# Moving two of the ten layer-1 residual subtractions per tile from the Vector engine to GpSimd, through a new SBUF buffer of products

A Trainium2 kernel in raw Bass, reviewed for correctness before it was run.

## The reference

~~~python
import numpy as np
import jax
import jax.numpy as jnp
def _softmax(x, axis=-1):
    return jax.nn.softmax(x, axis=axis)
def _gelu(x):
    return jax.nn.gelu(x, approximate=True)
def _silu(x):
    return jax.nn.silu(x)
def _sigmoid(x):
    return jax.nn.sigmoid(x)
def _layernorm(x, axis=-1, eps=1e-05):
    m = jnp.mean(x, axis=axis, keepdims=True)
    v = jnp.var(x, axis=axis, keepdims=True)
    return (x - m) / jnp.sqrt(v + eps)
def _scatter_add(tgt, idx, src, axis=0):
    return tgt.at[idx].add(src)
def _segment_sum(src, seg, n):
    return jax.ops.segment_sum(src, seg, n)
kernel_name = 'mk_dlrm_tower_d1_rec_r8_d70751'
def setup_inputs(seed: int=0):
    np.random.seed(seed)
    _w = jnp.asarray
    def _rec_inputs():
        import jax
        import jax.numpy as jnp
        _tk = jax.random.key(seed)
        dense_ctx = jax.random.normal(jax.random.fold_in(_tk, 190), (1024, 16), jnp.float32)
        ids = jnp.stack([jax.random.randint(jax.random.fold_in(_tk, 200 + f), (1024,), 0, v, jnp.int32) for f, v in enumerate([1250, 12500, 125000, 1000, 125000, 1250, 125000, 1250, 125000, 1000, 125000, 1250, 125000, 125000, 1250, 1250, 125000, 1000, 125000, 1000, 12500, 1000, 1000, 125000, 1250, 125000, 125000, 12500, 1250, 1000, 1250, 125000, 125000, 1250, 1250, 1000, 12500, 12500, 1250])], axis=1)
        tbl_0 = 0.05 * jax.random.normal(jax.random.fold_in(_tk, 500 + 0), (1250, 16), jnp.float32)
        tbl_1 = 0.05 * jax.random.normal(jax.random.fold_in(_tk, 500 + 1), (12500, 16), jnp.float32)
        tbl_2 = 0.05 * jax.random.normal(jax.random.fold_in(_tk, 500 + 2), (125000, 16), jnp.float32)
        tbl_3 = 0.05 * jax.random.normal(jax.random.fold_in(_tk, 500 + 3), (1000, 16), jnp.float32)
        tbl_4 = 0.05 * jax.random.normal(jax.random.fold_in(_tk, 500 + 4), (125000, 16), jnp.float32)
        tbl_5 = 0.05 * jax.random.normal(jax.random.fold_in(_tk, 500 + 5), (1250, 16), jnp.float32)
        tbl_6 = 0.05 * jax.random.normal(jax.random.fold_in(_tk, 500 + 6), (125000, 16), jnp.float32)
        tbl_7 = 0.05 * jax.random.normal(jax.random.fold_in(_tk, 500 + 7), (1250, 16), jnp.float32)
        tbl_8 = 0.05 * jax.random.normal(jax.random.fold_in(_tk, 500 + 8), (125000, 16), jnp.float32)
        tbl_9 = 0.05 * jax.random.normal(jax.random.fold_in(_tk, 500 + 9), (1000, 16), jnp.float32)
        tbl_10 = 0.05 * jax.random.normal(jax.random.fold_in(_tk, 500 + 10), (125000, 16), jnp.float32)
        tbl_11 = 0.05 * jax.random.normal(jax.random.fold_in(_tk, 500 + 11), (1250, 16), jnp.float32)
        tbl_12 = 0.05 * jax.random.normal(jax.random.fold_in(_tk, 500 + 12), (125000, 16), jnp.float32)
        tbl_13 = 0.05 * jax.random.normal(jax.random.fold_in(_tk, 500 + 13), (125000, 16), jnp.float32)
        tbl_14 = 0.05 * jax.random.normal(jax.random.fold_in(_tk, 500 + 14), (1250, 16), jnp.float32)
        tbl_15 = 0.05 * jax.random.normal(jax.random.fold_in(_tk, 500 + 15), (1250, 16), jnp.float32)
        tbl_16 = 0.05 * jax.random.normal(jax.random.fold_in(_tk, 500 + 16), (125000, 16), jnp.float32)
        tbl_17 = 0.05 * jax.random.normal(jax.random.fold_in(_tk, 500 + 17), (1000, 16), jnp.float32)
        tbl_18 = 0.05 * jax.random.normal(jax.random.fold_in(_tk, 500 + 18), (125000, 16), jnp.float32)
        tbl_19 = 0.05 * jax.random.normal(jax.random.fold_in(_tk, 500 + 19), (1000, 16), jnp.float32)
        tbl_20 = 0.05 * jax.random.normal(jax.random.fold_in(_tk, 500 + 20), (12500, 16), jnp.float32)
        tbl_21 = 0.05 * jax.random.normal(jax.random.fold_in(_tk, 500 + 21), (1000, 16), jnp.float32)
        tbl_22 = 0.05 * jax.random.normal(jax.random.fold_in(_tk, 500 + 22), (1000, 16), jnp.float32)
        tbl_23 = 0.05 * jax.random.normal(jax.random.fold_in(_tk, 500 + 23), (125000, 16), jnp.float32)
        tbl_24 = 0.05 * jax.random.normal(jax.random.fold_in(_tk, 500 + 24), (1250, 16), jnp.float32)
        tbl_25 = 0.05 * jax.random.normal(jax.random.fold_in(_tk, 500 + 25), (125000, 16), jnp.float32)
        tbl_26 = 0.05 * jax.random.normal(jax.random.fold_in(_tk, 500 + 26), (125000, 16), jnp.float32)
        tbl_27 = 0.05 * jax.random.normal(jax.random.fold_in(_tk, 500 + 27), (12500, 16), jnp.float32)
        tbl_28 = 0.05 * jax.random.normal(jax.random.fold_in(_tk, 500 + 28), (1250, 16), jnp.float32)
        tbl_29 = 0.05 * jax.random.normal(jax.random.fold_in(_tk, 500 + 29), (1000, 16), jnp.float32)
        tbl_30 = 0.05 * jax.random.normal(jax.random.fold_in(_tk, 500 + 30), (1250, 16), jnp.float32)
        tbl_31 = 0.05 * jax.random.normal(jax.random.fold_in(_tk, 500 + 31), (125000, 16), jnp.float32)
        tbl_32 = 0.05 * jax.random.normal(jax.random.fold_in(_tk, 500 + 32), (125000, 16), jnp.float32)
        tbl_33 = 0.05 * jax.random.normal(jax.random.fold_in(_tk, 500 + 33), (1250, 16), jnp.float32)
        tbl_34 = 0.05 * jax.random.normal(jax.random.fold_in(_tk, 500 + 34), (1250, 16), jnp.float32)
        tbl_35 = 0.05 * jax.random.normal(jax.random.fold_in(_tk, 500 + 35), (1000, 16), jnp.float32)
        tbl_36 = 0.05 * jax.random.normal(jax.random.fold_in(_tk, 500 + 36), (12500, 16), jnp.float32)
        tbl_37 = 0.05 * jax.random.normal(jax.random.fold_in(_tk, 500 + 37), (12500, 16), jnp.float32)
        tbl_38 = 0.05 * jax.random.normal(jax.random.fold_in(_tk, 500 + 38), (1250, 16), jnp.float32)
        _rk = jax.random.fold_in(_tk, 7)
        W_top1 = 0.0693375 * jax.random.normal(jax.random.fold_in(_tk, 801), (208, 512), jnp.float32)
        W_top2 = 0.0441942 * jax.random.normal(jax.random.fold_in(_tk, 802), (512, 256), jnp.float32)
        W_top3 = 0.0625 * jax.random.normal(jax.random.fold_in(_tk, 803), (256, 1), jnp.float32)
        b_top1 = jnp.zeros((512,), jnp.float32)
        b_top2 = jnp.zeros((256,), jnp.float32)
        return (dense_ctx, ids, tbl_0, tbl_1, tbl_2, tbl_3, tbl_4, tbl_5, tbl_6, tbl_7, tbl_8, tbl_9, tbl_10, tbl_11, tbl_12, tbl_13, tbl_14, tbl_15, tbl_16, tbl_17, tbl_18, tbl_19, tbl_20, tbl_21, tbl_22, tbl_23, tbl_24, tbl_25, tbl_26, tbl_27, tbl_28, tbl_29, tbl_30, tbl_31, tbl_32, tbl_33, tbl_34, tbl_35, tbl_36, tbl_37, tbl_38, W_top1, b_top1, W_top2, b_top2, W_top3)
    dense_ctx, ids, tbl_0, tbl_1, tbl_2, tbl_3, tbl_4, tbl_5, tbl_6, tbl_7, tbl_8, tbl_9, tbl_10, tbl_11, tbl_12, tbl_13, tbl_14, tbl_15, tbl_16, tbl_17, tbl_18, tbl_19, tbl_20, tbl_21, tbl_22, tbl_23, tbl_24, tbl_25, tbl_26, tbl_27, tbl_28, tbl_29, tbl_30, tbl_31, tbl_32, tbl_33, tbl_34, tbl_35, tbl_36, tbl_37, tbl_38, W_top1, b_top1, W_top2, b_top2, W_top3 = _rec_inputs()
    def _L0_rec_setup():
        import jax, jax.numpy as jnp
        import numpy as np
        key = jax.random.key(seed)
        k1, k2, k3 = jax.random.split(key, 3)
        B, F0, D = (1024, 39, 16)
        L = 128
        hash_x = jax.random.normal(k1, (B, F0, D), dtype=jnp.float32)
        W0 = jax.random.normal(k2, (F0 * F0, L), dtype=jnp.float32) * 0.05
        W1 = jax.random.normal(k3, (F0 * (L // 2), L), dtype=jnp.float32) * 0.05
        return {'hash_x': hash_x, 'W0': W0, 'W1': W1}
    _L0_rec_all = _L0_rec_setup()
    _L0_rec_in = {k: v for k, v in _L0_rec_all.items() if k in ('W0', 'W1')}
    del _L0_rec_all
    return {'dense_ctx': dense_ctx, 'ids': ids, 'tbl_0': tbl_0, 'tbl_1': tbl_1, 'tbl_2': tbl_2, 'tbl_3': tbl_3, 'tbl_4': tbl_4, 'tbl_5': tbl_5, 'tbl_6': tbl_6, 'tbl_7': tbl_7, 'tbl_8': tbl_8, 'tbl_9': tbl_9, 'tbl_10': tbl_10, 'tbl_11': tbl_11, 'tbl_12': tbl_12, 'tbl_13': tbl_13, 'tbl_14': tbl_14, 'tbl_15': tbl_15, 'tbl_16': tbl_16, 'tbl_17': tbl_17, 'tbl_18': tbl_18, 'tbl_19': tbl_19, 'tbl_20': tbl_20, 'tbl_21': tbl_21, 'tbl_22': tbl_22, 'tbl_23': tbl_23, 'tbl_24': tbl_24, 'tbl_25': tbl_25, 'tbl_26': tbl_26, 'tbl_27': tbl_27, 'tbl_28': tbl_28, 'tbl_29': tbl_29, 'tbl_30': tbl_30, 'tbl_31': tbl_31, 'tbl_32': tbl_32, 'tbl_33': tbl_33, 'tbl_34': tbl_34, 'tbl_35': tbl_35, 'tbl_36': tbl_36, 'tbl_37': tbl_37, 'tbl_38': tbl_38, 'W_top1': W_top1, 'b_top1': b_top1, 'W_top2': W_top2, 'b_top2': b_top2, 'W_top3': W_top3, 'L0_rec_W0': _L0_rec_in['W0'], 'L0_rec_W1': _L0_rec_in['W1']}
def reference(dense_ctx, ids, tbl_0, tbl_1, tbl_2, tbl_3, tbl_4, tbl_5, tbl_6, tbl_7, tbl_8, tbl_9, tbl_10, tbl_11, tbl_12, tbl_13, tbl_14, tbl_15, tbl_16, tbl_17, tbl_18, tbl_19, tbl_20, tbl_21, tbl_22, tbl_23, tbl_24, tbl_25, tbl_26, tbl_27, tbl_28, tbl_29, tbl_30, tbl_31, tbl_32, tbl_33, tbl_34, tbl_35, tbl_36, tbl_37, tbl_38, W_top1, b_top1, W_top2, b_top2, W_top3, L0_rec_W0, L0_rec_W1):
    import jax
    import jax.numpy as jnp
    def _L0_rec_ref(hash_x, W0, W1):
        import jax, jax.numpy as jnp
        import numpy as np
        x0 = hash_x
        B, F0, D = x0.shape
        L = W0.shape[1]
        z0 = jnp.einsum('bid,bjd->bdij', x0, x0).reshape(B, D, F0 * F0)
        cur0 = jax.nn.relu(jnp.einsum('bdk,kl->bld', z0, W0))
        next_h, direct0 = jnp.split(cur0, 2, axis=1)
        Fk = next_h.shape[1]
        z1 = jnp.einsum('bid,bjd->bdij', x0, next_h).reshape(B, D, F0 * Fk)
        cur1 = jax.nn.relu(jnp.einsum('bdk,kl->bld', z1, W1))
        result = jnp.concatenate([direct0, cur1], axis=1)
        return jnp.sum(result, axis=-1)
    e = jnp.stack([tbl_0[ids[:, 0]], tbl_1[ids[:, 1]], tbl_2[ids[:, 2]], tbl_3[ids[:, 3]], tbl_4[ids[:, 4]], tbl_5[ids[:, 5]], tbl_6[ids[:, 6]], tbl_7[ids[:, 7]], tbl_8[ids[:, 8]], tbl_9[ids[:, 9]], tbl_10[ids[:, 10]], tbl_11[ids[:, 11]], tbl_12[ids[:, 12]], tbl_13[ids[:, 13]], tbl_14[ids[:, 14]], tbl_15[ids[:, 15]], tbl_16[ids[:, 16]], tbl_17[ids[:, 17]], tbl_18[ids[:, 18]], tbl_19[ids[:, 19]], tbl_20[ids[:, 20]], tbl_21[ids[:, 21]], tbl_22[ids[:, 22]], tbl_23[ids[:, 23]], tbl_24[ids[:, 24]], tbl_25[ids[:, 25]], tbl_26[ids[:, 26]], tbl_27[ids[:, 27]], tbl_28[ids[:, 28]], tbl_29[ids[:, 29]], tbl_30[ids[:, 30]], tbl_31[ids[:, 31]], tbl_32[ids[:, 32]], tbl_33[ids[:, 33]], tbl_34[ids[:, 34]], tbl_35[ids[:, 35]], tbl_36[ids[:, 36]], tbl_37[ids[:, 37]], tbl_38[ids[:, 38]]], axis=1)
    z = _L0_rec_ref(e, L0_rec_W0, L0_rec_W1)
    z = z.reshape(z.shape[0], -1)
    h = jnp.concatenate([z, dense_ctx], axis=1)
    h = jnp.maximum(h @ W_top1 + b_top1, 0.0)
    h = jnp.maximum(h @ W_top2 + b_top2, 0.0)
    y = h @ W_top3
    return y
_drawn_inputs = setup_inputs
def setup_inputs(seed=0):
    import zlib
    import numpy as np
    out = dict(_drawn_inputs(seed))
    spreads = {'b_top1': (0.0, 0.8), 'b_top2': (0.0, 0.449)}
    factors = {'tbl_0': 8.0,
     'tbl_1': 8.0,
     'tbl_2': 8.0,
     'tbl_3': 8.0,
     'tbl_4': 8.0,
     'tbl_5': 8.0,
     'tbl_6': 8.0,
     'tbl_7': 8.0,
     'tbl_8': 8.0,
     'tbl_9': 8.0,
     'tbl_10': 8.0,
     'tbl_11': 8.0,
     'tbl_12': 8.0,
     'tbl_13': 8.0,
     'tbl_14': 8.0,
     'tbl_15': 8.0,
     'tbl_16': 8.0,
     'tbl_17': 8.0,
     'tbl_18': 8.0,
     'tbl_19': 8.0,
     'tbl_20': 8.0,
     'tbl_21': 8.0,
     'tbl_22': 8.0,
     'tbl_23': 8.0,
     'tbl_24': 8.0,
     'tbl_25': 8.0,
     'tbl_26': 8.0,
     'tbl_27': 8.0,
     'tbl_28': 8.0,
     'tbl_29': 8.0,
     'tbl_30': 8.0,
     'tbl_31': 8.0,
     'tbl_32': 8.0,
     'tbl_33': 8.0,
     'tbl_34': 8.0,
     'tbl_35': 8.0,
     'tbl_36': 8.0,
     'tbl_37': 8.0,
     'tbl_38': 8.0,
     'L0_rec_W1': 8.0}
    for name, (base, spread) in spreads.items():
        noise = np.random.default_rng([zlib.crc32(name.encode()), seed]).standard_normal(out[name].shape)
        drawn = base * np.exp(spread * noise) if base else spread * noise
        out[name] = jnp.asarray(drawn.astype(out[name].dtype))
    for name, factor in factors.items():
        out[name] = (out[name] * factor).astype(out[name].dtype)
    return out
~~~

## The kernel before

This version passed the check below.

~~~python
from contextlib import ExitStack
import numpy as np
import concourse.bass as bass
from concourse import mybir
ALU = mybir.AluOpType
ACT = mybir.ActivationFunctionType
AX = mybir.AxisListType
F32 = mybir.dt.float32
F32R = mybir.dt.float32r
BF16 = mybir.dt.bfloat16
I32 = mybir.dt.int32
P = 128
BATCH, FIELDS, DIM, MAPS = 1024, 39, 16, 128
NEXT = MAPS // 2
DENSE, TOP1, TOP2 = 16, 512, 256
BLOCKS = BATCH // P
QUARTERS = 4
TILES = BLOCKS * QUARTERS
DT = DIM // QUARTERS
BANK = 512
COLS = DT * P
PAIR = 2
WIDE = PAIR * COLS
SHIFTS = FIELDS // 2 + 1
REP = 3
ROWS0 = REP * FIELDS
CH0 = -(-SHIFTS // REP)
CH1 = -(-FIELDS // 2)
PARTS = 3
SELS = CH0 + CH1
STEPS0 = -(-CH0 // PAIR)
STEPS1 = CH1 // PAIR
TILE_EVENTS = "110" * STEPS0 + "1T1"
AHEAD = {"1": 0, "0": 2, "T": 3}
RING = 4
LOOK = 4
HEAD_EVENTS = [("T", 0), ("T", 1)] + [("0", 0)] * STEPS0 + [("0", 1)] * STEPS0 + [("T", 2)] + [("-", None)] * LOOK
SLOTS = 3
NBUF = 7
NSQ = 4
LOW_LAG = 1
RELU_LAG = LOOK
SUM_LAG = RELU_LAG + 2
GATHER_FIRST, FIRST_TABLES = 21, 29
GATHER_REST = 13
SPLIT_AT = 16
def plan():
    events, done = [], {}
    def add(kind, tile):
        if tile is None or tile < TILES:
            n = done.get((kind, tile), 0)
            done[kind, tile] = n + 1
            events.append((kind, tile, PAIR * n))
    for kind, tile in HEAD_EVENTS:
        add(kind, tile)
    for t in range(TILES):
        for kind in TILE_EVENTS:
            add(kind, t + AHEAD[kind])
    return events
def pairs():
    a = -np.ones((ROWS0, CH0), np.int64)
    b = -np.ones((ROWS0, CH0), np.int64)
    for s in range(SHIFTS):
        for f in range(FIELDS):
            g = (f + s) % FIELDS
            a[s % REP * FIELDS + f, s // REP] = f * FIELDS + g
            if s:
                b[s % REP * FIELDS + f, s // REP] = g * FIELDS + f
    return a, b
def selections():
    sel = np.zeros((PARTS, FIELDS, SELS, P), np.float32)
    for s in range(SHIFTS):
        for f in range(FIELDS):
            for g in (f, (f + s) % FIELDS):
                sel[:, g, s // REP, s % REP * FIELDS + f] = 1
    for f in range(FIELDS):
        sel[:, f, CH0 + f // 2, f % 2 * NEXT:f % 2 * NEXT + NEXT] = 1
    return sel.reshape(PARTS * FIELDS, SELS, P)
def own_squares():
    fold = np.zeros((ROWS0, CH0, FIELDS), np.float32)
    for s in range(SHIFTS):
        for f in range(FIELDS):
            for g in {f, (f + s) % FIELDS}:
                fold[s % REP * FIELDS + f, s // REP, g] = -1 if s else 2
    return fold
def build(nc, ids, tables, sel_in, fold_in, w0a_in, w0b_in, w1_in, dense_in, top1_in, b1_in, top2_in, b2_in,
          top3_in, eye_in, out):
    events = plan()
    n_ev = len(events)
    head = len(HEAD_EVENTS)
    per_tile = len(TILE_EVENTS)
    per_block = QUARTERS * per_tile
    tile_at = [head + per_tile * t for t in range(TILES - max(AHEAD.values()))]
    KR = PARTS * FIELDS
    counted = {"fills": "T01", "steps": "01", "copies": "T", "steps0": "0", "steps1": "1"}
    upto = {}
    for name, kinds in counted.items():
        n, upto[name] = 0, []
        for kind, _, _ in events:
            n += kind in kinds
            upto[name].append(n)
    a_block = {name: to[tile_at[2 * QUARTERS]] - to[tile_at[QUARTERS]] for name, to in upto.items()}
    def through(name, e, i):
        return upto[name][e] + i * a_block[name]
    first, last = {}, {}
    for e, (kind, tile, c) in enumerate(events):
        first.setdefault((kind, tile), e)
        last[kind, tile] = e
    def buf(e):
        return (upto["steps"][e] - 1) % NBUF
    def sq(e):
        return (upto["steps0"][e] - 1) % NSQ
    def before(e, back, kinds, name):
        return max(x for x in range(e) if events[x][0] in kinds and upto[name][x] == upto[name][e] - back)
    with ExitStack() as ctx:
        def sb(name, shape, dt=F32):
            return ctx.enter_context(nc.sbuf_tensor(name, shape, dt))
        def sem(name):
            return ctx.enter_context(nc.semaphore(name))
        ids_now = sb("ids_now", [P, FIELDS], I32)
        rows = sb("rows", [P, FIELDS * DIM])
        rest = sb("rest", [P, DIM, FIELDS])
        parts = sb("parts", [P, DIM, PARTS, FIELDS], BF16)
        xparts = sb("xparts", [KR, RING, COLS], BF16)
        hid = sb("hid", [P, RING, COLS])
        maps = sb("maps", [P, 2, QUARTERS, COLS])
        squares = sb("squares", [P, NSQ, WIDE])
        zh = sb("zh", [P, NBUF, WIDE], F32R)
        zl = sb("zl", [P, NBUF, WIDE], F32R)
        wh = sb("wh", [P, SELS, MAPS], F32R)
        wl = sb("wl", [P, SELS, MAPS], F32R)
        sel = sb("sel", [KR, SELS, P], BF16)
        fold = sb("fold", [ROWS0, CH0, FIELDS])
        eye = sb("eye", [P, P], BF16)
        feat_c = sb("feat_c", [P, BATCH])
        feat_d = sb("feat_d", [P, BATCH])
        top1 = sb("top1", [P, 2, TOP1])
        top2 = sb("top2", [P, TOP1 // P, TOP2])
        top3 = sb("top3", [P, TOP2 // P])
        b1 = sb("b1", [P, TOP1 // P])
        b2 = sb("b2", [P, TOP2 // P])
        y_row = sb("y_row", [1, BATCH])
        stage_sel = sb("stage_sel", [KR, SELS * P])
        stage_w1 = squares[:].rearrange("p a c -> p (a c)")[:, 0:CH1 * MAPS]
        stage_w0a = squares[:].rearrange("p a c -> p (a c)")[0:ROWS0, CH1 * MAPS:SELS * MAPS]
        stage_w0b = maps[:].rearrange("p a q c -> p (a q c)")[0:ROWS0, 0:CH0 * MAPS]
        stage_eye = maps[:].rearrange("p a q c -> p (a q c)")[:, CH0 * MAPS:CH0 * MAPS + P]
        act1 = squares[:].rearrange("p a c -> p (a c)").rearrange("p (m n) -> p m n", m=TOP1 // P)
        act2 = maps[:].rearrange("p a q c -> p (a q c)")[:, 0:TOP2 // P * BATCH].rearrange("p (m n) -> p m n", m=TOP2 // P)
        psum = ctx.enter_context(nc.psum_tensor("psum", [P, 8, BANK], F32))
        slot = [psum[:, PAIR * s:PAIR * s + PAIR, :] for s in range(SLOTS)]
        acc = [psum[:, SLOTS * PAIR + s, :] for s in range(2)]
        ids_loaded = sem("ids_loaded")
        w_loaded = sem("w_loaded")
        sel_loaded = sem("sel_loaded")
        top_loaded = sem("top_loaded")
        gathered = sem("gathered")
        split = sem("split")
        setup_v = sem("setup_v")
        folded = sem("folded")
        w_ready = sem("w_ready")
        sel_ready = sem("sel_ready")
        filled = sem("filled")
        copied = sem("copied")
        squared = sem("squared")
        multiplied = sem("multiplied")
        rounded = sem("rounded")
        low1 = sem("low1")
        low0 = sem("low0")
        summed = sem("summed")
        hid_ready = sem("hid_ready")
        direct_ready = sem("direct_ready")
        cur_ready = sem("cur_ready")
        direct_feats = sem("direct_feats")
        cur_feats = sem("cur_feats")
        top1_mm = sem("top1_mm")
        top1_act = sem("top1_act")
        top2_mm = sem("top2_mm")
        top2_act = sem("top2_act")
        top3_mm = sem("top3_mm")
        y_ready = sem("y_ready")
        stored = sem("stored")
        block = ctx.enter_context(nc.Block())
        loop_from, loop_to = 1, BLOCKS - 2
        def timeline(engine, slots_of):
            for e in range(-LOOK, tile_at[QUARTERS * loop_from]):
                slots_of(e, 0)
            with engine.Fori(0, loop_to - loop_from) as i:
                for e in range(tile_at[QUARTERS * loop_from], tile_at[QUARTERS * (loop_from + 1)]):
                    slots_of(e, i)
            for e in range(tile_at[QUARTERS * loop_to], n_ev + SUM_LAG + 4):
                slots_of(e, 0)
        def kind_of(e):
            return events[e][0] if 0 <= e < n_ev else None
        def place_of(e):
            return (e - head) // per_block, (e - head) % per_block
        @block.sync
        def _(sp):
            def load_ids(b):
                sp.dma_start(ids_now[:], ids[b]).then_inc(ids_loaded, 16)
            load_ids(0)
            sp.dma_start(stage_w0a, w0a_in).then_inc(w_loaded, 16)
            sp.dma_start(stage_w0b, w0b_in).then_inc(w_loaded, 16)
            sp.dma_start(fold[:], fold_in).then_inc(w_loaded, 16)
            sp.dma_start(stage_w1, w1_in).then_inc(w_loaded, 16)
            sp.dma_start(stage_sel[:], sel_in).then_inc(sel_loaded, 16)
            sp.dma_start(stage_eye, eye_in).then_inc(sel_loaded, 16)
            sp.dma_start(top1[:], top1_in).then_inc(top_loaded, 16)
            sp.dma_start(top2[:], top2_in).then_inc(top_loaded, 16)
            sp.dma_start(top3[:], top3_in).then_inc(top_loaded, 16)
            sp.dma_start(b1[:], b1_in).then_inc(top_loaded, 16)
            sp.dma_start(b2[:], b2_in).then_inc(top_loaded, 16)
            sp.wait_ge(setup_v, 1)
            sp.dma_start(feat_d[0:DENSE, :], dense_in).then_inc(top_loaded, 16)
            with sp.Fori(1, BLOCKS) as b:
                sp.wait_ge(gathered, b * (16 * FIELDS))
                sp.dma_start(ids_now[:], ids[bass.ds(b, 1)].rearrange("a p f -> (a p) f")).then_inc(ids_loaded, 16)
            sp.wait_ge(y_ready, 2)
            sp.dma_start(out, y_row[:]).then_inc(stored, 16)
            sp.wait_ge(stored, 16)
        @block.gpsimd
        def _(pool):
            def gather(f):
                pool.indirect_dma_start(rows[:, f * DIM:(f + 1) * DIM], None, tables[f],
                                        bass.IndirectOffsetOnAxis(ap=ids_now[:, f:f + 1], axis=0)).then_inc(gathered, 16)
            def gather_share(tables_, n, of):
                k = len(tables_)
                for f in tables_[k * n // of:k * (n + 1) // of]:
                    gather(f)
            def slots_of(e, i):
                if e < 0:
                    return
                b, at = place_of(e)
                start = GATHER_FIRST if e >= head else per_block - head
                if at == start and b + 2 < BLOCKS:
                    pool.wait_ge(ids_loaded, 16 * (b + 3) + i * 16)
                    pool.wait_ge(split, 4 * (b + 1) + 2 + i * 4)
                s = e - LOW_LAG
                if kind_of(s) == "0":
                    pool.wait_ge(squared, through("steps0", s, i))
                    k, q, w = buf(s), sq(s), COLS * min(PAIR, CH0 - events[s][2])
                    pool.tensor_tensor(zl[0:ROWS0, k, 0:w], squares[0:ROWS0, q, 0:w],
                                       zh[0:ROWS0, k, 0:w].bitcast(F32), ALU.subtract).then_inc(low0, 1)
                if at >= start and b + 2 < BLOCKS:
                    gather_share(range(FIRST_TABLES), at - start, per_block - start)
                if at < GATHER_REST and 0 <= b < BLOCKS - 1:
                    gather_share(range(FIRST_TABLES, FIELDS), at, GATHER_REST)
            pool.wait_ge(ids_loaded, 16)
            for f in range(FIELDS):
                gather(f)
            timeline(pool, slots_of)
        @block.vector
        def _(dve):
            rows_df = rows[:].rearrange("p (f d) -> p d f", d=DIM)
            def split_rows(n, b, i):
                if n == 0:
                    dve.wait_ge(gathered, 16 * FIELDS * (b + 1) + i * (16 * FIELDS))
                    if b > 0:
                        dve.wait_ge(filled, through("fills", first["T", QUARTERS * b - 1], i))
                    ins = dve.tensor_copy(parts[:, :, 0, :], rows_df)
                else:
                    dve.wait_ge(split, 4 * b + n + i * 4)
                if n == 1:
                    ins = dve.tensor_tensor(rest[:], rows_df, parts[:, :, 0, :], ALU.subtract)
                if n == 2:
                    ins = dve.tensor_copy(parts[:, :, 1, :], rest[:])
                if n == 3:
                    ins = dve.tensor_tensor(parts[:, :, 2, :], rest[:], parts[:, :, 1, :], ALU.subtract)
                ins.then_inc(split, 1)
            def multiply(e, i):
                _, tile, c = events[e]
                if c == 0:
                    dve.wait_ge(hid_ready, tile + 1 + i * QUARTERS)
                dve.wait_ge(filled, through("fills", e, i))
                s = slot[e % SLOTS]
                dve.tensor_tensor(s, s, hid[:, tile % RING:tile % RING + 1, :].to_broadcast([P, PAIR, COLS]),
                                  ALU.mult).then_inc(multiplied, 1)
            def low(e, i):
                dve.wait_ge(rounded, through("steps1", e, i))
                dve.tensor_tensor(zl[:, buf(e), :], slot[e % SLOTS].rearrange("p a b -> p (a b)"),
                                  zh[:, buf(e), :].bitcast(F32), ALU.subtract).then_inc(low1, 1)
            def sum_dims(which, feat, lo, b, i, ready, feats):
                dve.wait_ge(ready, QUARTERS * (b + 1) + i * QUARTERS)
                to = feat[lo:P, b * P:b * P + P] if isinstance(i, int) else feat[lo:P, bass.ds(b * P + i * P, P)]
                dve.tensor_reduce(to, maps[lo:P, which].rearrange("p q (d b) -> p b (q d)", d=DT),
                                  AX.X, ALU.add).then_inc(feats, 1)
            def slots_of(e, i):
                b, at = place_of(e)
                if kind_of(e) == "1":
                    multiply(e, i)
                if kind_of(e - LOW_LAG) == "1":
                    low(e - LOW_LAG, i)
                if e >= head and b + 1 < BLOCKS and SPLIT_AT <= at < SPLIT_AT + 4:
                    split_rows(at - SPLIT_AT, b + 1, i)
                for c in range(BLOCKS):
                    if last["0", QUARTERS * c + QUARTERS - 1] + SUM_LAG == e:
                        sum_dims(0, feat_d, NEXT, c, i, direct_ready, direct_feats)
                    if last["1", QUARTERS * c + QUARTERS - 1] + SUM_LAG == e:
                        sum_dims(1, feat_c, 0, c, i, cur_ready, cur_feats)
            dve.memset(feat_d[0:NEXT, :], 0.0).then_inc(setup_v, 1)
            w0h = wh[0:ROWS0, 0:CH0, :].rearrange("p c m -> p (c m)")
            w0l = wl[0:ROWS0, 0:CH0, :].rearrange("p c m -> p (c m)")
            w1h = wh[:, CH0:SELS, :].rearrange("p c m -> p (c m)")
            w1l = wl[:, CH0:SELS, :].rearrange("p c m -> p (c m)")
            dve.wait_ge(w_loaded, 64)
            dve.tensor_tensor(stage_w0a, stage_w0a, stage_w0b, ALU.add).then_inc(setup_v, 1)
            dve.wait_ge(setup_v, 2)
            dve.tensor_scalar(stage_w0a, stage_w0a, 0.5, None, ALU.mult).then_inc(setup_v, 1)
            dve.wait_ge(sel_loaded, 32)
            dve.tensor_copy(sel[:].rearrange("p s m -> p (s m)"), stage_sel[:])
            dve.tensor_copy(eye[:], stage_eye).then_inc(sel_ready, 1)
            dve.wait_ge(folded, 1)
            dve.tensor_copy(stage_w0a[0:FIELDS, 0:MAPS], acc[0][0:FIELDS, 0:MAPS]).then_inc(setup_v, 1)
            dve.wait_ge(setup_v, 4)
            dve.tensor_copy(w0h, stage_w0a)
            dve.tensor_copy(w1h, stage_w1).then_inc(setup_v, 1)
            dve.wait_ge(setup_v, 5)
            dve.tensor_tensor(w0l, stage_w0a, w0h.bitcast(F32), ALU.subtract)
            dve.tensor_tensor(w1l, stage_w1, w1h.bitcast(F32), ALU.subtract).then_inc(w_ready, 1)
            for n in range(4):
                split_rows(n, 0, 0)
            timeline(dve, slots_of)
            for n in range(2):
                dve.wait_ge(top3_mm, n + 1)
                dve.tensor_copy(y_row[:, n * BANK:(n + 1) * BANK], psum[0:1, 4 + n, :]).then_inc(y_ready, 1)
        @block.scalar
        def _(act):
            def copy_out(e, i):
                act.wait_ge(filled, through("fills", e, i))
                src = slot[e % SLOTS][0:KR, 0, :].bitcast(BF16)[:, 0:COLS]
                act.copy(xparts[:, events[e][1] % RING, :], src).then_inc(copied, 1)
            def square(e, i):
                act.wait_ge(filled, through("fills", e, i))
                if upto["steps0"][e] > NSQ:
                    act.wait_ge(low0, through("steps0", e, i) - NSQ)
                if upto["steps"][e] > NBUF:
                    act.wait_ge(summed, through("steps", e, i) - NBUF)
                n = min(PAIR, CH0 - events[e][2])
                src = slot[e % SLOTS][0:ROWS0, 0:n, :].rearrange("p a b -> p (a b)")
                act.activation(squares[0:ROWS0, sq(e), 0:n * COLS], src, ACT.Square)
                act.activation(zh[0:ROWS0, buf(e), 0:n * COLS], src, ACT.Square).then_inc(squared, 1)
            def round_high(e, i):
                act.wait_ge(multiplied, through("steps1", e, i))
                if upto["steps"][e] > NBUF:
                    act.wait_ge(summed, through("steps", e, i) - NBUF)
                act.copy(zh[:, buf(e), :], slot[e % SLOTS].rearrange("p a b -> p (a b)")).then_inc(rounded, 1)
            def relu0(tile, i):
                a = acc[(tile + 1) % 2]
                act.wait_ge(summed, through("steps", last["0", tile], i))
                act.activation(hid[0:NEXT, tile % RING, :], a[0:NEXT], ACT.Relu)
                act.activation(hid[NEXT:P, tile % RING, :], a[0:NEXT], ACT.Relu).then_inc(hid_ready, 1)
                if tile >= QUARTERS and tile % QUARTERS == 0:
                    act.wait_ge(direct_feats, tile // QUARTERS + i)
                act.activation(maps[NEXT:P, 0, tile % QUARTERS, :], a[NEXT:P], ACT.Relu).then_inc(direct_ready, 1)
            def relu1(tile, i):
                act.wait_ge(summed, through("steps", last["1", tile], i))
                if tile >= QUARTERS and tile % QUARTERS == 0:
                    act.wait_ge(cur_feats, tile // QUARTERS + i)
                act.activation(maps[:, 1, tile % QUARTERS, :], acc[tile % 2], ACT.Relu).then_inc(cur_ready, 1)
            def slots_of(e, i):
                if kind_of(e) == "1":
                    round_high(e, i)
                if kind_of(e) == "0":
                    square(e, i)
                if kind_of(e) == "T":
                    copy_out(e, i)
                for tile in range(TILES):
                    if last["0", tile] + RELU_LAG == e:
                        relu0(tile, i)
                    if last["1", tile] + RELU_LAG == e:
                        relu1(tile, i)
            act.wait_ge(w_ready, 1)
            timeline(act, slots_of)
            act.wait_ge(top_loaded, 6 * 16)
            for n in range(2):
                for m in range(TOP1 // P):
                    act.wait_ge(top1_mm, n * (TOP1 // P) + m + 1)
                    act.activation(act1[:, m, n * BANK:(n + 1) * BANK], psum[:, n * 4 + m, :], ACT.Relu,
                                   bias=b1[:, m:m + 1]).then_inc(top1_act, 1)
            for n in range(2):
                for m in range(TOP2 // P):
                    act.wait_ge(top2_mm, n * (TOP2 // P) + m + 1)
                    act.activation(act2[:, m, n * BANK:(n + 1) * BANK], psum[:, n * 2 + m, :], ACT.Relu,
                                   bias=b2[:, m:m + 1]).then_inc(top2_act, 1)
        @block.tensor
        def _(pe):
            def fill(e, i):
                kind, tile, c = events[e]
                uses = [x for x in range(e % SLOTS, e, SLOTS) if events[x][0] != "-"]
                if uses:
                    was = events[uses[-1]][0]
                    name = {"T": "copies", "0": "steps0", "1": "steps1"}[was]
                    pe.wait_ge({"T": copied, "0": squared, "1": low1}[was], through(name, uses[-1], i))
                to = slot[e % SLOTS]
                if kind == "T":
                    pe.wait_ge(split, 4 * (tile // QUARTERS) + 4 + i * 4)
                    flat = to[0:KR, 0, :].bitcast(BF16)
                    for d in range(DT):
                        src = parts[:, tile % QUARTERS * DT + d, :, :].rearrange("p r f -> p (r f)")
                        ins = pe.transpose(flat[:, d * P:(d + 1) * P], src, eye[:])
                    ins.then_inc(filled, 1)
                    return
                if kind == "0" and c == 0:
                    pe.wait_ge(copied, through("copies", first["T", tile], i))
                m, s, end = (P, CH0 + c, SELS) if kind == "1" else (ROWS0, c, CH0)
                for n in range(min(PAIR, end - s)):
                    ins = pe.matmul(to[0:m, n, :], sel[:, s + n, 0:m], xparts[:, tile % RING, :], start=True, stop=True)
                ins.then_inc(filled, 1)
            def product(e, i):
                kind, tile, c = events[e]
                k = buf(e)
                r, w, end = (ROWS0, c, CH0) if kind == "0" else (P, CH0 + c, SELS)
                a = acc[(tile + 1 - int(kind)) % 2]
                if c == 0 and kind == "0" and tile == 2:
                    pe.wait_ge(direct_ready, 1)
                if c == 0 and kind == "0" and tile >= 3:
                    pe.wait_ge(cur_ready, tile - 2 + i * QUARTERS)
                if c == 0 and kind == "1":
                    pe.wait_ge(direct_ready, min(tile + 2, TILES) + i * QUARTERS)
                if kind == "0":
                    pe.wait_ge(squared, through("steps0", e, i))
                else:
                    pe.wait_ge(rounded, through("steps1", e, i))
                n_ = min(PAIR, end - w)
                for j, (w_, z_) in enumerate(((wh, zh), (wl, zh), (wh, zl))):
                    if j == 2 and kind == "0":
                        pe.wait_ge(low0, through("steps0", e, i))
                    if j == 2 and kind == "1":
                        pe.wait_ge(low1, through("steps1", e, i))
                    for n in range(n_):
                        ins = pe.matmul(a, w_[0:r, w + n, :], z_[0:r, k, n * COLS:(n + 1) * COLS],
                                        start=(c == 0 and j == 0 and n == 0),
                                        stop=(w + n_ == end and j == 2 and n == n_ - 1))
                ins.then_inc(summed, 1)
            def slots_of(e, i):
                if kind_of(e) in ("0", "1"):
                    product(e, i)
                if kind_of(e + LOOK) in ("T", "0", "1"):
                    fill(e + LOOK, i)
            pe.wait_ge(setup_v, 3)
            for c in range(CH0):
                ins = pe.matmul(acc[0][0:FIELDS, 0:MAPS], fold[:, c, :], stage_w0a[:, c * MAPS:(c + 1) * MAPS],
                                start=(c == 0), stop=(c == CH0 - 1))
            ins.then_inc(folded, 1)
            pe.wait_ge(sel_ready, 1)
            pe.wait_ge(w_ready, 1)
            timeline(pe, slots_of)
            pe.wait_ge(top_loaded, 6 * 16)
            pe.wait_ge(direct_feats, BLOCKS)
            pe.wait_ge(cur_feats, BLOCKS)
            for n in range(2):
                for m in range(TOP1 // P):
                    for q, f in enumerate((feat_c, feat_d)):
                        ins = pe.matmul(psum[:, n * 4 + m, :], top1[:, q, m * P:(m + 1) * P],
                                        f[:, n * BANK:(n + 1) * BANK], start=(q == 0), stop=(q == 1))
                    ins.then_inc(top1_mm, 1)
            for n in range(2):
                pe.wait_ge(top1_act, (n + 1) * (TOP1 // P))
                for m in range(TOP2 // P):
                    for q in range(TOP1 // P):
                        ins = pe.matmul(psum[:, n * 2 + m, :], top2[:, q, m * P:(m + 1) * P],
                                        act1[:, q, n * BANK:(n + 1) * BANK], start=(q == 0), stop=(q == TOP1 // P - 1))
                    ins.then_inc(top2_mm, 1)
            for n in range(2):
                pe.wait_ge(top2_act, (n + 1) * (TOP2 // P))
                for q in range(TOP2 // P):
                    ins = pe.matmul(psum[0:1, 4 + n, :], top3[:, q:q + 1], act2[:, q, n * BANK:(n + 1) * BANK],
                                    start=(q == 0), stop=(q == TOP2 // P - 1))
                ins.then_inc(top3_mm, 1)
def kernel(**inputs):
    import concourse.bacc as bacc
    from concourse.bass_utils import run_bass_kernel_spmd
    nc = bacc.Bacc("TRN2", target_bir_lowering=False, num_devices=1)
    arrays = {}
    def given(name, a):
        a = np.ascontiguousarray(a)
        arrays[name] = a
        return nc.dram_tensor(name, a.shape, mybir.dt.from_np(a.dtype), kind="ExternalInput").ap()
    def rows_of(w, index):
        w = np.concatenate([w, np.zeros((1, w.shape[1]), w.dtype)])
        return w[index].reshape(index.shape[0], -1)
    w0 = np.asarray(inputs["L0_rec_W0"])
    w1 = np.asarray(inputs["L0_rec_W1"])
    a, b = pairs()
    w1_at = np.arange(CH1)[None, :] * P + np.arange(P)[:, None]
    w1_at[w1_at >= FIELDS * NEXT] = -1
    t1 = np.asarray(inputs["W_top1"])
    top1 = np.zeros((P, 2, TOP1), t1.dtype)
    top1[:, 0] = t1[NEXT:NEXT + MAPS]
    top1[NEXT:, 1] = t1[0:NEXT]
    top1[0:DENSE, 1] = t1[NEXT + MAPS:]
    args = [
        given("ids_dram", np.asarray(inputs["ids"]).reshape(BLOCKS, P, FIELDS)),
        [given(f"tbl_{f}_dram", np.asarray(inputs[f"tbl_{f}"])) for f in range(FIELDS)],
        given("sel_dram", selections().reshape(PARTS * FIELDS, SELS * P)),
        given("fold_dram", own_squares()),
        given("w0a_dram", rows_of(w0, a)),
        given("w0b_dram", rows_of(w0, b)),
        given("w1_dram", rows_of(w1, w1_at)),
        given("dense_dram", np.asarray(inputs["dense_ctx"]).T),
        given("top1_dram", top1),
        given("b1_dram", np.asarray(inputs["b_top1"]).reshape(-1, P).T),
        given("top2_dram", np.asarray(inputs["W_top2"]).reshape(-1, P, TOP2).transpose(1, 0, 2)),
        given("b2_dram", np.asarray(inputs["b_top2"]).reshape(-1, P).T),
        given("top3_dram", np.asarray(inputs["W_top3"]).reshape(-1, P).T),
        given("eye_dram", np.eye(P, dtype=np.float32)),
        nc.dram_tensor("y_dram", (1, BATCH), F32, kind="ExternalOutput").ap(),
    ]
    build(nc, *args)
    r = run_bass_kernel_spmd(nc, [arrays], core_ids=[0])
    return r.results[0]["y_dram"].reshape(BATCH, 1)
~~~

## The change

Each layer-1 step splits its product into a rounded high part and a low residual, and until now the Vector engine computed every residual from PSUM. GpSimd cannot read PSUM, so for event positions 0 and 12 of each tile the product now goes to a two-deep SBUF buffer, `products`. ScalarE rounds from that buffer and GpSimd subtracts from it. The PSUM slot of such a step is free once the multiply has read it, and the residual semaphores are now split by engine into `low_v` and `low_p`.

~~~diff
--- before.py
+++ after.py
@@ -31,14 +31,16 @@
 STEPS0 = -(-CH0 // PAIR)
 STEPS1 = CH1 // PAIR
 TILE_EVENTS = "110" * STEPS0 + "1T1"
 AHEAD = {"1": 0, "0": 2, "T": 3}
+POOL_LOW = (0, 12)
 RING = 4
 LOOK = 4
 HEAD_EVENTS = [("T", 0), ("T", 1)] + [("0", 0)] * STEPS0 + [("0", 1)] * STEPS0 + [("T", 2)] + [("-", None)] * LOOK
 SLOTS = 3
 NBUF = 7
 NSQ = 4
+NKEPT = 2
 LOW_LAG = 1
 RELU_LAG = LOOK
 SUM_LAG = RELU_LAG + 2
 GATHER_FIRST, FIRST_TABLES = 21, 29
@@ -91,14 +93,18 @@
     per_tile = len(TILE_EVENTS)
     per_block = QUARTERS * per_tile
     tile_at = [head + per_tile * t for t in range(TILES - max(AHEAD.values()))]
     KR = PARTS * FIELDS
-    counted = {"fills": "T01", "steps": "01", "copies": "T", "steps0": "0", "steps1": "1"}
+    counted = {"fills": "T01p", "steps": "01p", "copies": "T", "steps0": "0", "steps1": "1p",
+               "kept": "p", "low_v": "1", "low_p": "0p"}
+    def by_pool(e):
+        return events[e][0] == "0" or (events[e][0] == "1" and e >= head and
+                                       (e - head) % per_tile in POOL_LOW and (e - head) // per_tile < len(tile_at))
     upto = {}
     for name, kinds in counted.items():
         n, upto[name] = 0, []
-        for kind, _, _ in events:
-            n += kind in kinds
+        for e, (kind, _, _) in enumerate(events):
+            n += ("p" if kind == "1" and by_pool(e) else kind) in kinds
             upto[name].append(n)
     a_block = {name: to[tile_at[2 * QUARTERS]] - to[tile_at[QUARTERS]] for name, to in upto.items()}
     def through(name, e, i):
         return upto[name][e] + i * a_block[name]
@@ -109,10 +115,10 @@
     def buf(e):
         return (upto["steps"][e] - 1) % NBUF
     def sq(e):
         return (upto["steps0"][e] - 1) % NSQ
-    def before(e, back, kinds, name):
-        return max(x for x in range(e) if events[x][0] in kinds and upto[name][x] == upto[name][e] - back)
+    def kept(e):
+        return (upto["kept"][e] - 1) % NKEPT
     with ExitStack() as ctx:
         def sb(name, shape, dt=F32):
             return ctx.enter_context(nc.sbuf_tensor(name, shape, dt))
         def sem(name):
@@ -124,8 +130,9 @@
         xparts = sb("xparts", [KR, RING, COLS], BF16)
         hid = sb("hid", [P, RING, COLS])
         maps = sb("maps", [P, 2, QUARTERS, COLS])
         squares = sb("squares", [P, NSQ, WIDE])
+        products = sb("products", [P, NKEPT, WIDE])
         zh = sb("zh", [P, NBUF, WIDE], F32R)
         zl = sb("zl", [P, NBUF, WIDE], F32R)
         wh = sb("wh", [P, SELS, MAPS], F32R)
         wl = sb("wl", [P, SELS, MAPS], F32R)
@@ -164,10 +171,10 @@
         copied = sem("copied")
         squared = sem("squared")
         multiplied = sem("multiplied")
         rounded = sem("rounded")
-        low1 = sem("low1")
-        low0 = sem("low0")
+        low_v = sem("low_v")
+        low_p = sem("low_p")
         summed = sem("summed")
         hid_ready = sem("hid_ready")
         direct_ready = sem("direct_ready")
         cur_ready = sem("cur_ready")
@@ -239,9 +246,13 @@
                 if kind_of(s) == "0":
                     pool.wait_ge(squared, through("steps0", s, i))
                     k, q, w = buf(s), sq(s), COLS * min(PAIR, CH0 - events[s][2])
                     pool.tensor_tensor(zl[0:ROWS0, k, 0:w], squares[0:ROWS0, q, 0:w],
-                                       zh[0:ROWS0, k, 0:w].bitcast(F32), ALU.subtract).then_inc(low0, 1)
+                                       zh[0:ROWS0, k, 0:w].bitcast(F32), ALU.subtract).then_inc(low_p, 1)
+                if kind_of(s) == "1" and by_pool(s):
+                    pool.wait_ge(rounded, through("steps1", s, i))
+                    pool.tensor_tensor(zl[:, buf(s), :], products[:, kept(s), :], zh[:, buf(s), :].bitcast(F32),
+                                       ALU.subtract).then_inc(low_p, 1)
                 if at >= start and b + 2 < BLOCKS:
                     gather_share(range(FIRST_TABLES), at - start, per_block - start)
                 if at < GATHER_REST and 0 <= b < BLOCKS - 1:
                     gather_share(range(FIRST_TABLES, FIELDS), at, GATHER_REST)
@@ -271,15 +282,21 @@
                 _, tile, c = events[e]
                 if c == 0:
                     dve.wait_ge(hid_ready, tile + 1 + i * QUARTERS)
                 dve.wait_ge(filled, through("fills", e, i))
-                s = slot[e % SLOTS]
-                dve.tensor_tensor(s, s, hid[:, tile % RING:tile % RING + 1, :].to_broadcast([P, PAIR, COLS]),
+                s = to = slot[e % SLOTS]
+                if by_pool(e):
+                    to = products[:, kept(e), :].rearrange("p (a b) -> p a b", a=PAIR)
+                    if upto["kept"][e] > NKEPT:
+                        was = max(x for x in range(e) if upto["kept"][x] == upto["kept"][e] - NKEPT and by_pool(x)
+                                  and events[x][0] == "1")
+                        dve.wait_ge(low_p, through("low_p", was, i))
+                dve.tensor_tensor(to, s, hid[:, tile % RING:tile % RING + 1, :].to_broadcast([P, PAIR, COLS]),
                                   ALU.mult).then_inc(multiplied, 1)
             def low(e, i):
                 dve.wait_ge(rounded, through("steps1", e, i))
                 dve.tensor_tensor(zl[:, buf(e), :], slot[e % SLOTS].rearrange("p a b -> p (a b)"),
-                                  zh[:, buf(e), :].bitcast(F32), ALU.subtract).then_inc(low1, 1)
+                                  zh[:, buf(e), :].bitcast(F32), ALU.subtract).then_inc(low_v, 1)
             def sum_dims(which, feat, lo, b, i, ready, feats):
                 dve.wait_ge(ready, QUARTERS * (b + 1) + i * QUARTERS)
                 to = feat[lo:P, b * P:b * P + P] if isinstance(i, int) else feat[lo:P, bass.ds(b * P + i * P, P)]
                 dve.tensor_reduce(to, maps[lo:P, which].rearrange("p q (d b) -> p b (q d)", d=DT),
@@ -287,9 +304,9 @@
             def slots_of(e, i):
                 b, at = place_of(e)
                 if kind_of(e) == "1":
                     multiply(e, i)
-                if kind_of(e - LOW_LAG) == "1":
+                if kind_of(e - LOW_LAG) == "1" and not by_pool(e - LOW_LAG):
                     low(e - LOW_LAG, i)
                 if e >= head and b + 1 < BLOCKS and SPLIT_AT <= at < SPLIT_AT + 4:
                     split_rows(at - SPLIT_AT, b + 1, i)
                 for c in range(BLOCKS):
@@ -331,9 +348,10 @@
                 act.copy(xparts[:, events[e][1] % RING, :], src).then_inc(copied, 1)
             def square(e, i):
                 act.wait_ge(filled, through("fills", e, i))
                 if upto["steps0"][e] > NSQ:
-                    act.wait_ge(low0, through("steps0", e, i) - NSQ)
+                    was = max(x for x in range(e) if upto["steps0"][x] == upto["steps0"][e] - NSQ and events[x][0] == "0")
+                    act.wait_ge(low_p, through("low_p", was, i))
                 if upto["steps"][e] > NBUF:
                     act.wait_ge(summed, through("steps", e, i) - NBUF)
                 n = min(PAIR, CH0 - events[e][2])
                 src = slot[e % SLOTS][0:ROWS0, 0:n, :].rearrange("p a b -> p (a b)")
@@ -342,9 +360,10 @@
             def round_high(e, i):
                 act.wait_ge(multiplied, through("steps1", e, i))
                 if upto["steps"][e] > NBUF:
                     act.wait_ge(summed, through("steps", e, i) - NBUF)
-                act.copy(zh[:, buf(e), :], slot[e % SLOTS].rearrange("p a b -> p (a b)")).then_inc(rounded, 1)
+                src = products[:, kept(e), :] if by_pool(e) else slot[e % SLOTS].rearrange("p a b -> p (a b)")
+                act.copy(zh[:, buf(e), :], src).then_inc(rounded, 1)
             def relu0(tile, i):
                 a = acc[(tile + 1) % 2]
                 act.wait_ge(summed, through("steps", last["0", tile], i))
                 act.activation(hid[0:NEXT, tile % RING, :], a[0:NEXT], ACT.Relu)
@@ -387,11 +406,17 @@
             def fill(e, i):
                 kind, tile, c = events[e]
                 uses = [x for x in range(e % SLOTS, e, SLOTS) if events[x][0] != "-"]
                 if uses:
-                    was = events[uses[-1]][0]
-                    name = {"T": "copies", "0": "steps0", "1": "steps1"}[was]
-                    pe.wait_ge({"T": copied, "0": squared, "1": low1}[was], through(name, uses[-1], i))
+                    was = uses[-1]
+                    if events[was][0] == "T":
+                        pe.wait_ge(copied, through("copies", was, i))
+                    elif events[was][0] == "0":
+                        pe.wait_ge(squared, through("steps0", was, i))
+                    elif by_pool(was):
+                        pe.wait_ge(multiplied, through("steps1", was, i))
+                    else:
+                        pe.wait_ge(low_v, through("low_v", was, i))
                 to = slot[e % SLOTS]
                 if kind == "T":
                     pe.wait_ge(split, 4 * (tile // QUARTERS) + 4 + i * 4)
                     flat = to[0:KR, 0, :].bitcast(BF16)
@@ -422,12 +447,12 @@
                 else:
                     pe.wait_ge(rounded, through("steps1", e, i))
                 n_ = min(PAIR, end - w)
                 for j, (w_, z_) in enumerate(((wh, zh), (wl, zh), (wh, zl))):
-                    if j == 2 and kind == "0":
-                        pe.wait_ge(low0, through("steps0", e, i))
-                    if j == 2 and kind == "1":
-                        pe.wait_ge(low1, through("steps1", e, i))
+                    if j == 2 and by_pool(e):
+                        pe.wait_ge(low_p, through("low_p", e, i))
+                    elif j == 2:
+                        pe.wait_ge(low_v, through("low_v", e, i))
                     for n in range(n_):
                         ins = pe.matmul(a, w_[0:r, w + n, :], z_[0:r, k, n * COLS:(n + 1) * COLS],
                                         start=(c == 0 and j == 0 and n == 0),
                                         stop=(w + n_ == end and j == 2 and n == n_ - 1))
~~~

## The check

The check is the build for the chip, then a run in the instruction-level simulator with its race detector on. The run must end, and the outputs must be finite and agree with the reference within bounds. The ways it can end:

A. it passes
B. a data race: two accesses to the same memory (SBUF, PSUM or DRAM) that nothing orders, a PSUM bank conflict among them
C. a semaphore race: a wait that different increments can meet, or an increment or clear that is not ordered with a wait and can change what the wait sees
D. deadlock or hang: instructions wait on each other for ever, whether the build finds the cycle, the simulator stops, or the run times out
E. NaN or inf turns up in an output or on the way
F. wrong values: finite, but they differ from the reference by more than the check allows
G. a read of memory that was never written or still holds another tile's data, or an access out of bounds
H. the build refuses the kernel: no space, an operand or instruction that the hardware rules do not allow, or a check of the builder such as low-precision accumulation
I. the chip stops the program with an error

## The review, before the run

**Which events move.** `TILE_EVENTS` is `110110110110` followed by `1T1`, 15 events, and positions 0 and 12 are both "1". `head` is also 15. Events stay periodic through tile 28, and `(e - head) // per_tile < len(tile_at)` stops the rule at 29 tiles. The irregular tail (tiles 29 to 31) therefore stays on the Vector engine.

**Counts.** Per block of 60 events:
- `steps1` is 40, `steps0` 16, `steps` 56, `kept` 8, `low_v` 32 and `low_p` 24.
- 8 is a multiple of `NKEPT`, 56 of `NBUF`, 16 of `NSQ` and 60 of `SLOTS`. Buffer indices fixed in the `Fori` body therefore hold on every trip.
- Lookbacks from the loop (events 75 to 134) reach at most 15 events, so they never fall into the irregular head. `through(..., i)` is linear there.

**Semaphores.** Only GpSimd increments `low_p`, once per "0" and once per moved "1", in event order. Only the Vector engine increments `low_v`. Waits in `product`, `square`, `multiply` and `fill` use the matching name, and no use of `low0`, `low1` or the removed `before` remains.

**`products`.**
- The Vector engine writes it. ScalarE reads it after `multiplied`, and GpSimd reads it after `rounded`, which ScalarE raises only after seeing `multiplied`.
- Reuse is two moved events later, 15 events on. It is guarded by `dve.wait_ge(low_p, through("low_p", was, i))`, where `was` is exactly the earlier holder.
- GpSimd's subtraction itself waited on `rounded`, so this wait also covers ScalarE's read. The old code already relied on such transitive ordering when PE refilled a slot after `low1`.

**PSUM slots.** For a moved step only the Vector multiply reads the slot. `pe.wait_ge(multiplied, through("steps1", was, i))` is therefore enough before the refill, since `round_high` switches its source to `products`. Unmoved steps still wait for the residual through `low_v`. No bank is shared without an order.

**`zh` and `zl`.** GpSimd writes `zl[:, buf(s), :]` after `rounded`. ScalarE raised that only after `summed` reached `steps - NBUF`, so the matmuls on the old contents are finished. `product` waits for `low_p` before its third group and raises `summed` after it, so `zh` is not overwritten under GpSimd's read.

**Ordering lost by the earlier slot release.** `hid`, `xparts`, `maps` and the accumulators do not depend on it. A hidden-ring slot is rewritten after a later `summed`, and every layer-1 product before that waited for `rounded`, hence for the multiply that read `hid`.

**Deadlock.** PE at slot e needs GpSimd up to e+1, the Vector engine up to e+2 and ScalarE up to e+1 (e+2 once, in the head).
- Vector slot e needs PE slot e-4, ScalarE e-1 and, for `products`, GpSimd e-14.
- ScalarE slot e needs Vector slot e, PE at or before e-4 and, for `squares`, GpSimd at or before e-3.
- GpSimd slot e needs ScalarE e-1.
- Every cycle goes strictly back in events.
- GpSimd's other block, the `split` wait at block position 21, needs Vector position 17. That position depends only on GpSimd work well before 21.

**Space and operands.** `products` adds 8 KiB per partition. The total is about 185 KiB, against roughly 208 KiB usable according to the Trainium skill's page "SBUF — State Buffer". The multiply has one PSUM and one SBUF input, and its output view is `[128, 2, 512]` like the slot. GpSimd touches only SBUF. Its subtraction into `F32R` with a bitcast `zh` has the form already used for layer 0.

**Initialisation and numerics.** Each "1" fill writes all 128 partitions and both banks, since `CH1` is 20. The multiply then fills the whole `products` slot. The arithmetic is the same fp32 product, rounding and subtraction, with only the place changed.

**Least trusted place.** The early slot release in `fill`, together with the two-deep reuse of `products`, deserves the least trust. Both waits carry the right counts.

Chances: A 94%, B 2%, C 1%, D 1%, E 0.3%, F 0.7%, G 0.3%, H 0.5%, I 0.2%.

Forecast: A.

## The result

The version passed the check.

## Why

The only run of this version shown is the pass. The reasons below come from reading the code, and none of the slips named was run.

**PSUM slot released early.** For a moved step, `fill` waits with `pe.wait_ge(multiplied, through("steps1", was, i))`. That is enough only because both later readers left the slot: `round_high` takes `products[:, kept(e), :] if by_pool(e)`, and GpSimd reads `products` too. Unmoved steps still wait on `low_v`, after ScalarE's and the Vector engine's last reads. Two slips would break this:
- Releasing an unmoved step at `multiplied` would let PE overwrite a slot still being read.
- Waiting for `low_v` on a moved step would count only earlier unmoved residuals. At position 12 PE could then refill the slot before the multiply had read it. At position 0, from tile 1 on, PE's product of the event before already waits for a residual that follows that multiply in the Vector stream.

**One counter, two kinds of step.** GpSimd raises `low_p` for every "0" and every moved "1", one per slot, in event order. The table entry is `"low_p": "0p"`, and `product` waits for `through("low_p", e, i)`. At the last "0" of tile 28's events, `steps0` is 8 + 29·4 = 124. `low_p` there is 124 + 28·2 + 1 = 181. Keeping the old `steps0` count on the shared semaphore would pass 57 increments early, and PE could read `zl` before GpSimd wrote it.

**The relabelled kind.** A moved step counts as "p", so every total kept from the version before that covers it needs the letter: `"fills": "T01p"`, `"steps": "01p"`, `"steps1": "1p"`. Without "p" in "fills", the Vector engine's `filled` waits would be too low and a multiply could read a slot ahead of its matmuls.

**`products`.** The chain runs from multiply through `multiplied` to ScalarE's round, then through `rounded` to GpSimd's subtraction. Reuse comes 15 events later, and `dve.wait_ge(low_p, through("low_p", was, i))` names the earlier holder. PE already orders this reuse as well. The fill of event e is issued at PE slot e-4, after the product of event e-15, which itself waited for `low_p`. The explicit wait would carry the weight with `NKEPT = 1`, where positions 12 and the next 0 are only three events apart.

**`zl` with two writers.** A buffer may pass from the Vector engine to GpSimd. The path is `low_v`, then the product, `summed`, ScalarE's wait for `through("steps", e, i) - NBUF`, `rounded` (`squared` for a "0" step), and GpSimd's write.

**The loop.** One block adds 60 events, 56 steps, 8 kept steps, 32 `low_v` and 24 `low_p`. Since 60, 56 and 8 are multiples of `SLOTS`, `NBUF` and `NKEPT`, the slot, `zh`/`zl` and `products` indices fixed in the loop body suit every trip.

**Values.** The product, the rounding and the subtraction are the same operations on the same operands. Only the place of the product and the subtracting engine change.

The pass does not show which waits are needed, how close the outputs came to the bounds, or whether the version is faster.

## On a chip

The pass leaves the timing on a chip open. The Trainium skill's page "SBUF — State Buffer" says GpSimd shares an SBUF port pair with the Vector engine, so the added GpSimd subtractions can block Vector instructions that use that pair, or be blocked by them. No chip run is shown, so the agreement of float32r results there is also open.

## The review in hindsight

The forecast of A was right. The deciding step was on the PSUM slots: "For a moved step only the Vector multiply reads the slot", checked against the switched source in `round_high`. The second was matching each wait to the new per-engine counters, with block totals of 32 and 24.

One refinement is missing. The review put the two-deep reuse of `products` among the least trusted places and treated the Vector wait as its guard. `fill(e + LOOK, i)` comes after `product(e, i)` in the PE stream, and that product waits for `low_p`. Reuse at a distance of 15 events was therefore already ordered through `filled`. The early release in `fill` and the `low_p` count in `product` are places where a slip would leave accesses unordered.

## What to carry to other kernels

When work moves from one engine to another, list every remaining reader of the old buffer before releasing it earlier. Here the release at `multiplied` holds because ScalarE's round and the residual subtraction, now on GpSimd, both read the SBUF copy. When two kinds of step share one semaphore, recompute each wait from a count of both kinds, check that the increments come in the counted order (here from one engine, in event order), and check the increments per loop trip. Where buffer indices are fixed in a loop body, check that the uses per trip are a multiple of the buffer depth.
